# A change to a kernel

A Trainium2 kernel in Tile. Each change is traced through the code before it is run; then its result is given, and at the end why.

## The inputs

From the reference program:

~~~python
kernel_name = 'mk_flamingo_gated_d2_seqx_r4_ec4d10'
~~~

The reference program's inputs, by name, type and shape:

~~~text
x: float32 [4, 1024, 256]
ctx_1024: float32 [4, 77, 256]
mask_BxSxS2_bk0: bool [4, 1024, 77]
mask_1x1xSxS2_bk0: bool [1, 1, 1024, 77]
g_xattn: float32 [2]
g_ffn: float32 [2]
L0_xattn_Wq: float32 [256, 256]
L0_xattn_Wk: float32 [256, 256]
L0_xattn_Wv: float32 [256, 256]
L0_ffn_A: float32 [6, 100, 16]
L0_ffn_B: float32 [6, 16, 256]
L0_ffn_w_gate: float32 [256, 6]
L0_ffn_wt_w: float32 [256, 256]
L0_ffn_wt_b: float32 [256]
L0_ffn_wd_w: float32 [256, 256]
L0_ffn_wd_b: float32 [256]
L0_ffn_scale: float32 [1]
L1_xattn_Wv: float32 [16, 16]
L1_xattn_Wk: float32 [16, 16]
L1_xattn_Wq: float32 [16, 16]
L1_xattn_Wo: float32 [256, 256]
L1_xattn_bo: float32 [256]
L1_ffn_g_info: float32 [12, 2, 256]
L1_ffn_W_qkv: float32 [256, 768]
L1_ffn_W_proj: float32 [256, 256]
L1_ffn_b_proj: float32 [256]
~~~

## The kernel

This version passes the check below. Parts that the changes do not touch are left out, as marked.

~~~python
import math
from contextlib import ExitStack
import concourse.bass as bass
import concourse.tile as tile
from concourse import bass_isa, mybir
from concourse._compat import with_exitstack
from concourse.masks import make_identity
F32 = mybir.dt.float32
U8 = mybir.dt.uint8
BF16 = mybir.dt.bfloat16
AF = mybir.ActivationFunctionType
ALU = mybir.AluOpType
AX = mybir.AxisListType
PSUM = bass.MemoryType.PSUM
P = 128
B, S, C, S2 = 4, 1024, 256, 77
T = S // P
H, D, G, J = 16, 16, 4, 4
E, L = 6, 100
REG = 5
NQ = S + REG
CH = 512
LEAD = 12
EPS = 1e-5
ORDERED = ("PE", "DVE", "Activation", "Pool")
BIG = 2.0**100
EXP_ZERO = math.log(2.0**-126)
LOG_EPS = math.log(2.0**-23)
def bc(ap, axis, n):
    ap = ap.unsqueeze(axis)
    shape = list(ap.shape)
    shape[axis] = n
    return ap.to_broadcast(shape)
def drain(gen):
    for _ in gen:
        pass
class Plan:
    GAP = 200
    def __init__(self):
        self.work, self.size = [], {}
    def add(self, run, weights, after=(), take=(), give=()):
        self.work.append((run, weights, [a for a in after if a is not None], take, give))
        return len(self.work) - 1
    def run(self):
        n = len(self.work)
        end, where = [0] * n, [None] * n
# ... lines 47 to 49 left out
        for i, (_, _, after, _, give) in enumerate(self.work):
# ... lines 51 to 57 left out
        now = {}
        for _ in range(n):
            best = None
            for i in ready:
                _, weights, after, take, _ = self.work[i]
                at = 0
                for name in take:
                    if len(ring[name]) >= self.size[name]:
# ... lines 66 to 68 left out
                        at = max(at, freed[key])
# ... lines 70 to 95 left out
def block_kernel(ctx: ExitStack, tc: tile.TileContext, t_in: dict, out: bass.AP):
    nc = tc.nc
    pe, ve, se, gp = nc.tensor, nc.vector, nc.scalar, nc.gpsimd
    keep = ctx.enter_context(tc.tile_pool(name="keep", bufs=1))
    X = [keep.tile([P, T, C], F32, name=f"x{b}", tag=f"x{b}") for b in range(B)]
    XT = keep.tile([P, 2, B * S], F32, name="xt_last", tag="xt_last")
# ... lines 102 to 113 left out
    ident = keep.tile([P, P], F32, name="ident", tag="ident")
    make_identity(nc, ident)
    ones = keep.tile([2, P], F32, name="ones", tag="ones")
# ... lines 117 to 122 left out
    tg = keep.tile([P, 4], F32, name="tg", tag="tg")
    se.activation(tg, gates, AF.Tanh)
    w_qkv = keep.tile([P, 2, 3, C], F32, name="w_qkv", tag="w_qkv")
# ... lines 126 to 131 left out
    w_proj = keep.tile([P, 2, C], F32, name="w_proj", tag="w_proj")
# ... lines 133 to 146 left out
    val = keep.tile([P, B * T], F32, name="val", tag="val")
    gp.tensor_copy(val.rearrange("p (b t) -> p b t", t=T), bc(valid, 1, B))
    off = keep.tile([P, B * T], F32, name="off", tag="off")
# ... lines 150 to 156 left out
    ss_all = keep.tile([P, B * T, H], F32, name="ss_all", tag="ss_all")
    dot_all = keep.tile([P, B * T, H], F32, name="dot_all", tag="dot_all")
    with ExitStack() as abc:
        wts = abc.enter_context(tc.tile_pool(name="wts", bufs=1))
# ... lines 161 to 165 left out
            return ps1.tile(shape, F32, name=name, tag="bank")
# ... lines 167 to 184 left out
        scale = load(wts, "moe_scale", [P, 1], lambda a: a.partition_broadcast(P))
# ... lines 186 to 219 left out
        ps = bank("ps_bt", [P, 2, P])
# ... lines 221 to 224 left out
        ps = bank("ps_bwt", [P, 2, P])
# ... lines 226 to 232 left out
        ps = bank("ps_wall", [P, C])
# ... lines 234 to 239 left out
        ps = bank("ps_av0", [L, P])
# ... lines 241 to 247 left out
        ps = bank("ps_g", [P, P])
        pe.matmul(ps, wk1, wq1, start=True, stop=True)
# ... lines 250 to 282 left out
        ve.tensor_tensor(qgn, qgn, bc(nrm, 2, D), ALU.mult)
        ve.tensor_scalar_mul(qgn, qgn, 1.0 / H)
        w_sim = wts.tile([P, 2, C + H], F32, name="w_sim", tag="w_sim")
        for c in range(2):
            w_c = w_qkv[:, c, 0, :].rearrange("p (h d) -> p h d", d=D)
            ve.tensor_copy(w_sim[:, c, 0:C], w_qkv[:, c, 0, :])
            ve.tensor_tensor(sq, w_c, qgn, ALU.mult)
            ve.tensor_reduce(w_sim[:, c, C : C + H], sq, AX.X, ALU.add)
        setup.close()
        tmp = abc.enter_context(tc.tile_pool(name="tmp", bufs=2))
# ... lines 293 to 295 left out
        PE, DVE, ACT, POOL = "PE", "DVE", "ACT", "POOL"
        plan = Plan()
        plan.size = {
            "bank": 4, "wide": 2, "xn": 4, "xnp": 3, "two": 2, "w": 2, "z": 2, "rows": 2,
            "p1": 3, "pt": 2, "o1": 2, "sq": 1, "s0": 1, "v0n": 1,
# ... lines 301 to 303 left out
        def copy(e, dst, src):
            (se.copy if e == ACT else ve.tensor_copy)(dst, src)
        def scaled(e, dst, src, by):
            if e == ACT:
                se.activation(dst, src, AF.Copy, scale=by)
            else:
                ve.tensor_scalar(dst, src, by, None, ALU.mult)
        def times(e, dst, a, b_):
            (gp if e == POOL else ve).tensor_tensor(dst, a, b_, ALU.mult)
# ... lines 313 to 325 left out
        nm2_all, den2_all = stat("nm2_all", [NTL, H]), stat("den2_all", [NTL, H])
        nm0_all, den0_all = stat("nm0_all", [B]), stat("den0_all", [B])
        def layer_norm(n, b, m, after, reads=(), keep_xn=None):
            q, xb, t0 = b * T + 2 * m, X[b], 2 * m
# ... lines 330 to 339 left out
            def shifts(_):
                ve.scalar_tensor_tensor(shift, mv[:, :, 0], -1.0, rstd, ALU.mult, ALU.mult)
            def norm(e):
                to = got["xn"] = (
                    tmp.tile([P, 2, C], F32, name="xn", tag="xn", bufs=plan.size["xn"])
                    if keep_xn
                    else tmp.tile([P, 2, C], F32, name="xnp", tag="xnp", bufs=plan.size["xnp"])
                )
                for i in range(2):
                    src = xb[:, t0 + i, :]
                    if e == ACT:
                        se.activation(
                            to[:, i, :], src, AF.Identity, bias=shift[:, i : i + 1], scale=rstd[:, i : i + 1]
                        )
                    else:
                        ve.tensor_scalar(
                            to[:, i, :], src, mv[:, i, 0:1], rstd[:, i : i + 1], ALU.subtract, ALU.mult
                        )
            def turn(_):
                ps = got["ps"] = bank("ps_xt", [P, 2, 2 * P])
                for i in range(2):
                    for c in range(2):
                        pe.transpose(ps[:, c, i * P : i * P + P], got["xn"][:, i, c * P : c * P + P], ident)
            def out_(e):
                at = b * S + t0 * P
                copy(e, XT[:, :, at : at + 2 * P], got["ps"])
# ... lines 366 to 373 left out
        def first_layer(b):
            xb, xt = X[b], XT[:, :, b * S : b * S + S]
# ... lines 376 to 378 left out
            halves = []
            for h in range(2):
                def score(_, h=h):
                    if h not in got and "s" not in got:
                        got["s"] = tmp.tile([S2, S], F32, name="s0", tag="s0", bufs=1)
# ... lines 384 to 394 left out
                i1 = plan.add(
                    score,
                    {PE: 1770},
                    xts[2 * h : 2 * h + 2] + (halves[-1:] if h else []),
# ... lines 399 to 402 left out
                halves.append(plan.add(out_, both(585, 685), [i1], give=[("bank", i1)]))
            def mask(_):
                ve.copy_predicated(got["s"], mask0[:, b, :], tiny.to_broadcast([S2, S]))
                ve.tensor_reduce(nmax, got["s"], AX.X, ALU.max, negate=True)
            def exps(_):
                se.activation(got["s"], got["s"], AF.Exp, bias=nmax, accum_out=den)
            def value(_):
                ve.reciprocal(den, den)
                v = got["v"] = tmp.tile([S2, C], F32, name="v0n", tag="v0n", bufs=1)
                ve.tensor_scalar(v, v0[:, b, :], den, tg[:S2, 0:1], ALU.mult, ALU.mult)
            i2 = plan.add(mask, {DVE: 2600}, halves)
            i3 = plan.add(exps, {ACT: 1150}, [i2])
            i4 = plan.add(value, {DVE: 600}, [i3], take=["v0n"])
            done = []
            for m in range(T // 2):
# ... lines 418 to 422 left out
                def add_(_, m=m):
                    x2 = xb[:, 2 * m : 2 * m + 2, :]
                    ve.tensor_tensor(x2, x2, got["o", m], ALU.add)
                i5 = plan.add(weigh0, {PE: 900}, [i4], take=["bank"], give=[("s0", s_at), ("v0n", i4)])
                done.append(plan.add(add_, {DVE: 690}, [i5], give=[("bank", i5)]))
            return done, xts, halves
        def experts(b, g, after, reads):
            xb, xt = X[b], XT[:, :, b * S + g * N : b * S + g * N + N]
# ... lines 431 to 435 left out
            def ranks(_):
                two = act.tile([P, 2, N], F32, name="two", tag="two", bufs=plan.size["two"])
                got["xbt"], got["own"] = two[:, 0, :], two[:, 1, :]
# ... lines 439 to 441 left out
            def ranks_out(e):
                copy(e, got["xbt"], got["ps"])
            def gates_(_):
                ps = got["psg"] = bank("ps_g", [P, GT, E])
                for i in range(GT):
                    pe.transpose(ps[:, i, :], got["xbt"][0:E, i * P : i * P + P], ident[0:E, 0:E])
            def first_of(_):
                ps = got["psg"]
                ve.tensor_reduce(top, ps, AX.X, ALU.max)
                ve.tensor_tensor(pick, ps, bc(top, 2, E), ALU.is_equal)
                ve.tensor_tensor(pick, pick, bc(first, 1, GT), ALU.mult)
                ve.tensor_reduce(top, pick, AX.X, ALU.max)
                ve.tensor_tensor(pick, pick, bc(top, 2, E), ALU.is_equal)
            def spread(_):
                r = got["rows"] = rows_of[rows_taken[0] % plan.size["rows"]]
                rows_taken[0] += 1
                gp.tensor_copy(
                    r[:, :, 32:P].rearrange("p t (e r) -> p t e r", e=E), bc(pick, 3, 16)
                )
            def own_turn(_):
                ps = got["pso"] = bank("ps_own", [P, GT, P])
                for i in range(GT):
                    pe.transpose(ps[:, i, :], got["rows"][:, i, :], ident)
            def own_out(e):
                copy(e, got["own"], got["pso"].rearrange("p t n -> p (t n)"))
            def keep_own(e):
                times(e, got["xbt"], got["xbt"], got["own"])
            def logits(_):
# ... lines 470 to 472 left out
                w = act.tile([P, 2, N], F32, name="w", tag="w", bufs=plan.size["w"])
                got["a"] = w[:, 0, 0 : GT * L].rearrange("p (t l) -> p t l", l=L)
                got["at"], got["um"] = w[0:L, 1, :], w[:, 0, :]
            def greatest_(_):
                ve.tensor_reduce(nmax, got["psl"], AX.X, ALU.max, negate=True)
            def exps(_):
                for i in range(GT):
                    se.activation(
# ... lines 481 to 486 left out
            def inverse(_):
                ve.reciprocal(den, den)
            def normal(e):
                times(e, got["a"], got["a"], bc(den, 2, L))
            def a_turn(_):
                ps = got["psa"] = bank("ps_at", [L, GT, P])
                for i in range(GT):
                    pe.transpose(ps[:, i, :], got["a"][:, i, :], ident)
            def a_out(e):
                copy(e, got["at"], got["psa"].rearrange("l t n -> l (t n)"))
            def back(_):
                ps = got["psu"] = bank("ps_u", [P, N])
                pe.matmul(ps, a_val, got["at"], start=True, stop=True)
            def back_out(_):
                times(DVE, got["um"], got["psu"], got["own"])
# ... lines 502 to 519 left out
            for m in range(GT // 2):
                def outputs(_, m=m):
                    y = got["y", m] = bank("ps_y", [P, 2, C])
                    for i in range(2):
                        tok = slice((2 * m + i) * P, (2 * m + i + 1) * P)
                        for c in range(2):
                            pe.matmul(y[:, i, :], xt[:, c, tok], wd_t[:, c, :], start=c == 0, stop=False)
                        pe.matmul(y[:, i, :], got["um"][:, tok], w_all, start=False, stop=True)
                    got["z", m] = tmp.tile([P, 2, C], F32, name="z", tag="z", bufs=plan.size["z"])
                def z_out(e, m=m):
                    scaled(e, got["z", m], got["y", m], scale)
                def floor(_, m=m):
                    z = got["z", m]
                    low = tmp.tile([P, 2, C], U8, name="low", tag="low", bufs=2)
                    ve.tensor_scalar(low, z, EXP_ZERO, None, ALU.is_lt)
                    ve.copy_predicated(z, low, bc(log_eps.to_broadcast([P, C]), 1, 2))
# ... lines 536 to 538 left out
                def add_(_, m=m):
                    x2 = xb[:, t0 + 2 * m : t0 + 2 * m + 2, :]
                    ve.scalar_tensor_tensor(x2, got["z", m], tg[:, 2:3], x2, ALU.mult, ALU.add)
# ... lines 542 to 548 left out
        def by_heads(b, m, after, reads):
            xb = X[b]
            n4, xt_at, _ = layer_norm(2, b, m, [after], reads)
            def bias_out(_):
                x2 = xb[:, 2 * m : 2 * m + 2, :]
                gp.tensor_tensor(x2, x2, bc(bo, 1, 2), ALU.add)
            biased_at = plan.add(bias_out, {POOL: 1270}, [n4])
            users, done = [], []
            for t in (2 * m, 2 * m + 1):
                q, at = b * T + t, b * S + t * P
                xt = XT[:, :, at : at + P]
                nmax, den = nm2_all[:, q, :], den2_all[:, q, :]
                got = {}
                halves = []
                for c in range(2):
                    def score(_, c=c, t=t, xt=xt, got=got):
                        if c == 0:
                            got["p"] = act.tile([P, H, S2], F32, name="p1", tag="p1", bufs=plan.size["p1"])
                        ps = got[c] = ps2.tile([P, 2, 512], F32, name="ps_e", tag="wide")
                        for r in range(2):
                            pe.matmul(
                                ps[:, r, 0 : J * S2], ident_h, bc(bias1[:, t, :], 1, J), start=True, stop=False
# ... lines 571 to 579 left out
                    def greatest_(_, c=c, got=got, nmax=nmax):
                        ve.tensor_reduce(
                            nmax[:, 8 * c : 8 * c + 8].rearrange("p (r j) -> p r j", r=2),
                            got[c][:, :, 0 : J * S2].rearrange("p r (j k) -> p r j k", k=S2),
                            AX.X,
# ... lines 585 to 587 left out
                    def exps(_, c=c, got=got, nmax=nmax, den=den):
                        for i in range(2 * J):
                            r, j = divmod(i, J)
                            h = 8 * c + i
                            se.activation(
# ... lines 593 to 607 left out
                    halves.append(plan.add(exps, {ACT: 2450}, [i2], give=[("wide", i1)]))
                    users.append(i1)
                def inverse(_, den=den):
                    ve.reciprocal(den, den)
                def normal(e, got=got, den=den):
                    times(e, got["p"], got["p"], bc(den, 2, S2))
                i3 = plan.add(inverse, {DVE: 240}, halves)
                i4 = plan.add(normal, {POOL: 2250}, [i3])
                turned = []
                for g in range(G):
                    def turn(_, g=g, got=got):
                        if g == 0:
                            got["pt"] = act.tile([S2, H, P], F32, name="pt", tag="pt", bufs=plan.size["pt"])
                        ps = got["t", g] = bank("ps_pt", [S2, J, P])
                        for j in range(J):
                            pe.transpose(ps[:, j, :], got["p"][:, J * g + j, :], ident)
                    def turn_out(e, g=g, got=got):
                        copy(e, got["pt"][:, J * g : J * g + J, :], got["t", g])
                    i5 = plan.add(
# ... lines 627 to 629 left out
                        take=["bank"] if g else ["bank", "pt"],
# ... lines 631 to 635 left out
                def weigh1(_, got=got):
                    ps = got["o_ps"] = bank("ps_av", [P, 2, P])
                    for e in range(2):
                        for i in range(2):
                            for j in range(J):
                                h = 8 * e + 2 * j + i
                                pe.matmul(
                                    ps[32 * j : 32 * j + 32, e, :],
                                    v1[:, b, h, :],
                                    got["pt"][:, h, :],
# ... lines 646 to 648 left out
                    got["o"] = tmp.tile([P, 2, P], F32, name="o1", tag="o1", bufs=plan.size["o1"])
                def weigh_out(e, got=got):
                    copy(e, got["o"], got["o_ps"])
# ... lines 652 to 655 left out
                def add_(_, t=t, got=got):
                    x1 = xb[:, t, :]
                    ve.scalar_tensor_tensor(x1, got["y"], tg[:, 1:2], x1, ALU.mult, ALU.add)
                i6 = plan.add(weigh1, {PE: 1100}, turned, take=["bank", "o1"], give=[("pt", pt_at)])
# ... lines 660 to 664 left out
            q, at = b * T + 2 * m, b * S + 2 * m * P
            def queries(_):
                ps = got["q"] = ps2.tile([P, 2, 512], F32, name="ps_q", tag="wide")
                for i in range(2):
                    for c in range(2):
                        pe.matmul(
                            ps[:, i, 0 : C + H],
                            XT[:, c, at + i * P : at + i * P + P],
# ... lines 673 to 676 left out
                got["sq"] = tmp.tile([P, 2, C], F32, name="sq", tag="sq", bufs=plan.size["sq"])
            def square(_):
                se.activation(got["sq"], got["q"][:, :, 0:C], AF.Square)
            def dots(_):
                ve.tensor_copy(dot_all[:, q : q + 2, :], got["q"][:, :, C : C + H])
            def sums_(_):
                ve.tensor_reduce(
                    ss_all[:, q : q + 2, :].rearrange("p t h -> p (t h)"),
                    got["sq"].rearrange("p i (h d) -> p (i h) d", d=D),
                    AX.X,
                    ALU.add,
                )
            i1 = plan.add(queries, {PE: 2000}, [xt_at], take=["wide", "sq"])
            i2 = plan.add(square, {ACT: 600}, [i1], give=[("wide", i1)])
            i3 = plan.add(dots, {DVE: 190}, [i1], give=[("wide", i1)])
            i4 = plan.add(sums_, {DVE: 690}, [i2], give=[("sq", i1)])
            for i in range(2):
                def power(_, i=i):
                    ss = ss_all[:, q + i, :]
                    gp.tensor_tensor(ss, ss, mhalf.to_broadcast([P, H]), ALU.pow)
                plan.add(power, {POOL: 2720}, [i4])
        for b in range(B):
            done, _, reads = first_layer(b)
            for g in range(2):
                done2, users = experts(b, g, done, reads)
                for i in range(2):
                    by_heads(b, 2 * g + i, done2[i], users)
        ctx.enter_context(tc.manual_schedule(engines={getattr(mybir.EngineType, e) for e in ORDERED}))
        with tc.manual_schedule():
            plan.run()
# ... lines 707 to 745 stand in the diff
            for k in range(3):
# ... lines 747 to 830 stand in the diff
        gp.affine_select(
            by_group, by_group, [[32, G], [REG, J], [0, D]], ALU.is_ge, 0.0, base=REG - 1, channel_multiplier=-1
        )
        by_group = half5.rearrange("p (g j) r -> p g j r", g=G)
        gp.affine_select(
# ... lines 836 to 856 stand in the diff
        for h in range(2):
            ps = rbank("ps_rs", [P, CH])
            for g in range(G):
                pe.matmul(
                    ps[32 * g : 32 * g + 32, :],
                    qr[:, g, :],
                    KT[(b * G + g) % SLOTS][:, h * CH : h * CH + CH],
                    start=True,
                    stop=True,
                )
# ... lines 867 to 880 stand in the diff
                t = t4 * T // 2 + i
# ... lines 882 to 904 stand in the diff
        yield
    greatest = {}
    def maxima(u, k, js):
        t, h = divmod(k, 2)
        c, i = divmod(t, T // 2)
        if i == 0 and (u, c) not in greatest:
            greatest[u, c] = work.tile([P, J, T // 2, 2], F32, name="nm")
        nm = greatest[u, c]
        for j in js:
            r = slice(32 * j, 32 * j + 32)
            ps = rbank("ps_m", [P, CH])
            pe.matmul(
                ps, QT[u % SLOTS][r, t * P : t * P + P], KT[u % SLOTS][r, h * CH : h * CH + CH], start=True, stop=True
            )
            ve.tensor_reduce(nm[:, j, i, h : h + 1], ps, AX.X, ALU.max, negate=True)
    def maxima_end(u, c):
        n = T // 2
        nm = greatest.pop((u, c))
        least = work.tile([P, J, n], F32, name="nm1")
        ve.tensor_tensor(least, nm[:, :, :, 0], nm[:, :, :, 1], ALU.min)
        yield
        ps = rbank("ps_n", [J * n, P])
        pe.transpose(ps, least.rearrange("p j t -> p (j t)"), ident)
        nmt = work.tile([J * n, P], F32, name="nmt")
        ve.tensor_copy(nmt, ps)
        nc.sync.dma_start(out=QT[u % SLOTS][0:P:32, c * CH : c * CH + CH], in_=nmt)
        yield
    outs, sums = {}, {}
    def scores(u, ch, t, js, p):
        for j in js:
            r = slice(32 * j, 32 * j + 32)
            ps = rbank("sc", [P, CH])
            pe.matmul(
                ps, KT[u % SLOTS][r, t * P : t * P + P], QT[u % SLOTS][r, ch * CH : ch * CH + CH], start=True, stop=True
            )
# ... lines 940 to 962 stand in the diff
            sums[b] = work.tile([P, P], F32, name="sums")
        nc.sync.dma_start(out=sums[b][J * T * g : J * T * (g + 1), :], in_=o[0:P:32, :])
        for j in range(J):
            h = g * J + j
            at = h % 8 * D
            nc.sync.dma_start(out=outs[b][at : at + D, h // 8, :], in_=o[32 * j + 1 : 32 * j + 1 + D, :])
    def finish(b):
# ... lines 970 to 994 stand in the diff
        e, rows = g // 2, slice(64 * (g % 2), 64 * (g % 2) + 64)
        o, part = outs[b], sums[b][32 * g : 32 * g + 32, :]
        ve.reciprocal(part, part)
# ... lines 998 to 1005 stand in the diff
        gp.tensor_tensor(both, both, reg_out[b][rows, e, :], ALU.add)
        if g == G - 2:
            rest = slice(64, P)
            gp.memset(o[rest, e, :], 0.0)
            gp.tensor_copy(o[rest, e, 0:REG], reg_out[b][rest, e, :])
# ... lines 1011 to 1020 stand in the diff
        ps = rbank("ps_t", [P, n, P])
        for i in range(n):
            pe.transpose(ps[:, i, :], raw[NU - 1][:, c * CH + i * P : c * CH + i * P + P], ident)
        by_head = ps.rearrange("p i (j r) -> p i j r", r=2 * D)
        rs = work.tile([P, n, J], F32, name="rs")
        ve.reciprocal(rs, by_head[:, :, :, 0])
        if c == 0:
            ve.tensor_scalar_mul(rs[0:REG, 0, :], rs[0:REG, 0, :], 0.5)
        on = work.tile([P, n, P], F32, name="on", bufs=1)
        ve.tensor_tensor(
            on.rearrange("p i (j r) -> p i j r", r=2 * D), by_head, bc(rs, 3, 2 * D), ALU.mult
        )
        yield
        ps = rbank("ps_b", [P, n, P])
        for i in range(n):
            pe.transpose(ps[:, i, :], on[:, i, :], ident)
        se.copy(dst[:, c * CH : c * CH + C], ps[:, 0:2, :])
        (ve.tensor_copy if c else se.copy)(dst[:, c * CH + C : c * CH + CH], ps[:, 2:4, :])
        yield
    def first_part(t):
        ps = rbank("ps_o", [P, C])
        pe.matmul(ps, outs[B - 1][:, 1, t * P : t * P + P], w_proj[:, 1, :], start=True, stop=False)
        return ps
    def last_part(t, ps, o):
        b = B - 1
        pe.matmul(ps, o[:, t * P : t * P + P], w_pad, start=False, stop=True)
        x = X[b]
        ve.scalar_tensor_tensor(x[:, t, :], ps, tg[:, 3:4], x[:, t, :], ALU.mult, ALU.add)
        if t < T - 2 and t % 2:
            nc.sync.dma_start(
                out=out[b, (t - 1) * P : (t + 1) * P].rearrange("(t p) c -> p t c", p=P),
                in_=x[:, t - 1 : t + 1, :],
            )
        if t >= T - 2:
            (nc.scalar if t % 2 else nc.sync).dma_start(out=out[b, t * P : t * P + P], in_=x[:, t, :])
# ... lines 1056 to 1085 stand in the diff
            plan([at - 5, at - 4], maxima_end(u, c))
    end = 16 * NU
    last_o = last.tile([P, S], F32, name="last_o", tag="last_o")
    halves = [divided(c, last_o) for c in range(2)]
    before = None
    for k in range(-LEAD, end + 1):
        now = None
        um, km = divmod(k + LEAD, 16)
        attends = 0 <= k < end
        if attends:
# ... lines 1096 to 1123 stand in the diff
    assert not extra
    half = T // 2
    last_part(0, first_part(0), last_o)
    next(halves[1])
    for t in (1, 2):
        last_part(t, first_part(t), last_o)
    next(halves[1])
    last_part(3, first_part(3), last_o)
    begun = [first_part(t) for t in range(half, T)]
    for t in range(half, T):
        last_part(t, begun[t - half], last_o)
def _constants(np):
    p = np.arange(P)
    valid = np.ones((P, T), np.float32)
    valid[:REG, 0] = 0.0
    gather = np.zeros((P, G, H), np.float32)
    spread = np.zeros((H, G, P), np.float32)
    for g in range(G):
        for j in range(J):
            gather[32 * j, g, J * g + j] = 1.0
            spread[J * g + j, g, 32 * j : 32 * j + 32] = 1.0
    return {
        "valid": valid,
        "sel_gather": gather,
        "sel_spread": spread,
# ... lines 1149 to 1152 left out
def _by_head(np, w):
    out = np.zeros((H, 2 * D, C), w.dtype)
    out[:, D:, :] = w.reshape(H, D, C)
    return out.reshape(G, J * 2 * D, C)
def _laid_out(np, i):
    return {
# ... lines 1159 to 1181 left out
        "w_qkv": i["L1_ffn_W_qkv"].reshape(C, 3, G, J * D).transpose(0, 2, 1, 3).reshape(C, G, 3 * J * D),
        "w_proj": _by_head(np, i["L1_ffn_W_proj"]),
        "b_proj": i["L1_ffn_b_proj"].reshape(1, C),
    }
def kernel(**inputs):
# ... lines 1187 to 1197 left out
    out = nc.dram_tensor("out_0", (B, S, C), F32, kind="ExternalOutput").ap()
# ... lines 1199 to 1202 left out
~~~

## The check

Each version is built for the chip and then run in the instruction-level simulator with its race detector on. The run must end, and the outputs must be finite and agree with the reference within bounds. A version can fail by a data race, a semaphore race, a deadlock, NaN or inf, wrong values, a read of memory that it has not written, or a refusal by the build. The simulator fills memory that was never written with NaN and refuses most reads of bytes that still belong to an earlier tile. Tile gives a tile its slot at its first write; tiles of one tag take their slots in the order in which the code first writes them, while other ready work may be reordered; a deadlock over slots is found when the kernel is built. The race detector takes semaphore waits and drains, with what follows from them, as order. Queue order serves between TensorE's matmuls and transposes, except in the row-tile case below; on another engine it does not order a compute instruction's write after an earlier compute instruction's read, whatever the distance. It also counts as data races, when nothing orders them, two engines on one PSUM bank and 32-partition quadrant, reads included; two matmuls from different row tiles of one tiling mode into one bank and quadrant; and two Pool instructions in which different Q7 cores both read or both write the same 16 partitions, the cores being counted from each operand's start partition. A wait on an engine's compute instruction covers its earlier compute instructions. Most reads of SBUF or PSUM bytes last written under another tensor's name are refused, padding included.

## Change 1, to the kernel above

~~~diff
--- before.py
+++ after.py
@@ -707,39 +707,39 @@
     last = ctx.enter_context(tc.tile_pool(name="last", bufs=1))
     work = ctx.enter_context(tc.tile_pool(name="work", bufs=2))
     dram = ctx.enter_context(tc.tile_pool(name="dram", bufs=1, space=bass.MemoryType.DRAM))
-    ps_r = ctx.enter_context(tc.tile_pool(name="ps_r", bufs=7, space=PSUM))
-    ps_a = ctx.enter_context(tc.tile_pool(name="ps_a", bufs=1, space=PSUM))
+    ps_r = ctx.enter_context(tc.tile_pool(name="ps_r", bufs=8, space=PSUM))
     def rbank(name, shape):
         return ps_r.tile(shape, F32, name=name, tag="rbank")
     NT, NU, SLOTS = B * T, B * G, 4
     KT = [last.tile([P, S], F32, name=f"kt{i}", tag=f"kt{i}") for i in range(SLOTS)]
     QT = [last.tile([P, S], F32, name=f"qt{i}", tag=f"qt{i}") for i in range(SLOTS)]
-    V = [last.tile([P, T, H, D + 1], F32, name=f"v{i}", tag=f"v{i}") for i in range(2)]
+    NV = T * H * (D + 1)
+    V_all = [last.tile([P, NV + 15], F32, name=f"v{i}", tag=f"v{i}") for i in range(2)]
+    V = [v[:, 0:NV].rearrange("p (t h d) -> p t h d", t=T, h=H) for v in V_all]
     QR = [last.tile([P, G, 2 * D], F32, name=f"qr{i}", tag=f"qr{i}") for i in range(2)]
-    av = ps_a.tile([P, CH], F32, name="av", tag="av")
     cls_d = dram.tile([2, 3, B * S], F32, name="cls_d", tag="cls_d")
     rinv_d = [dram.tile([H, S], F32, name=f"rinv_d{b}", tag=f"rinv_d{b}") for b in range(B)]
     def project(b, e, s, queue=nc.sync):
         flat = work.tile([P, S], F32, name="flat", bufs=2)
-        for n in range(0, S, C):
-            ps = rbank("ps_qk", [P, C])
+        for n in range(0, S, CH):
+            ps = rbank("ps_qk", [P, CH])
             for c in range(2):
                 pe.matmul(
                     ps,
                     w_qkv[:, c, s, e * P : e * P + P],
-                    XT[:, c, b * S + n : b * S + n + C],
+                    XT[:, c, b * S + n : b * S + n + CH],
                     start=c == 0,
                     stop=c == 1,
                 )
-            se.copy(flat[:, n : n + C], ps)
-            if n < S - C:
+            se.copy(flat[:, n : n + CH], ps)
+            if n + CH < S:
                 yield
         for gl in range(2):
             dst = (KT if s else QT)[(b * G + 2 * e + gl) % SLOTS]
             for j in range(J):
                 at = (gl * J + j) * D
                 queue.dma_start(out=dst[32 * j + D : 32 * j + 2 * D, :], in_=flat[at : at + D, :])
-        yield
+            yield
     def classes(u, queues=(nc.sync, nc.sync)):
         b = u // G
         for s, dst in enumerate((QT[u % SLOTS], KT[u % SLOTS])):
@@ -747,84 +747,93 @@
                 if k or s == 0 and u >= SLOTS:
                     queues[s].dma_start(out=dst[k:P:32, :], in_=bc(cls_d[s, k, b * S : b * S + S], 0, J))
     def values(b):
-        for t in range(T):
-            ps = rbank("ps_v", [P, C])
-            at = b * S + t * P
-            for c in range(2):
-                pe.matmul(ps, XT[:, c, at : at + P], w_qkv[:, c, 2, :], start=c == 0, stop=c == 1)
-            se.copy(V[b % 2][:, t, :, 1 : 1 + D], ps.rearrange("p (h d) -> p h d", d=D))
+        for t in range(0, T, 2):
+            ps = rbank("ps_v", [P, 2, C])
+            for i in range(2):
+                at = b * S + (t + i) * P
+                for c in range(2):
+                    pe.matmul(ps[:, i, :], XT[:, c, at : at + P], w_qkv[:, c, 2, :], start=c == 0, stop=c == 1)
+            se.copy(V[b % 2][:, t : t + 2, :, 1 : 1 + D], ps.rearrange("p i (h d) -> p i h d", d=D))
             yield
-    for i in range(2):
-        ve.memset(KT[i], 1.0)
-        ve.memset(QT[i], 0.0)
-    ve.memset(av, 0.0)
-    gp.memset(V[0][:, :, :, 0], 1.0)
-    rows3 = last.tile([NT, 2, 3, P], F32, name="rows3", tag="rows3")
-    gp.memset(rows3[:, 0, 0, :], 0.0)
-    gp.memset(rows3[:, 1, 0, :], 1.0)
-    drain(project(0, 0, 1, nc.scalar))
-    drain(project(0, 0, 0))
-    ve.tensor_tensor(dot_all, dot_all, ss_all, ALU.mult)
-    sim = last.tile([P, NT], F32, name="sim", tag="sim")
-    ve.tensor_reduce(sim, dot_all, AX.X, ALU.add)
-    ends = last.tile([P, 2], F32, name="ends", tag="ends")
-    cand = last.tile([P, 2, NT], F32, name="cand", tag="cand")
-    ve.tensor_tensor(cand[:, 0], sim, off, ALU.add)
-    ve.tensor_tensor(cand[:, 1], off, sim, ALU.subtract)
-    ve.tensor_reduce(ends, cand, AX.X, ALU.max)
-    value = values(0)
-    ps = rbank("ps_e", [2, P])
-    pe.transpose(ps, ends, ident)
-    next(value)
-    end2 = last.tile([2, 1], F32, name="end2", tag="end2")
-    ve.tensor_reduce(end2, ps, AX.X, ALU.max)
-    diag = last.tile([2, 2], F32, name="diag", tag="diag")
-    ve.tensor_scalar(diag, ident[0:2, 0:2], end2, None, ALU.mult)
-    ps = rbank("ps_far", [P, 2])
-    pe.matmul(ps, ones, diag, start=True, stop=True)
-    far = last.tile([P, 2], F32, name="far", tag="far")
-    ve.tensor_copy(far, ps)
-    span = last.tile([P, 1], F32, name="span", tag="span")
-    ve.tensor_tensor(span, far[:, 0:1], far[:, 1:2], ALU.add)
-    ve.reciprocal(span, span)
-    ve.tensor_scalar(sim, sim, far[:, 1:2], span, ALU.add, ALU.mult)
-    pos = last.tile([P, NT], F32, name="pos", tag="pos")
-    ve.scalar_tensor_tensor(pos, sim, 0.9, val, ALU.is_gt, ALU.mult)
-    neg = last.tile([P, NT], F32, name="neg", tag="neg")
-    ve.tensor_tensor(neg, val, pos, ALU.subtract)
-    next(value)
-    ps = rbank("ps_c", [NT, 2, P])
-    pe.transpose(ps[:, 0, :], pos, ident)
-    pe.transpose(ps[:, 1, :], neg, ident)
-    ve.tensor_scalar(rows3[:, 0, 1, :], ps[:, 1, :], -1.0, 1.0, ALU.mult, ALU.add)
-    se.activation(rows3[:, 1, 1, :], ps[:, 1, :], AF.Copy, scale=-BIG)
-    ve.tensor_copy(rows3[:, 0, 2, :], ps[:, 1, :])
-    se.activation(rows3[:, 1, 2, :], ps[:, 0, :], AF.Copy, scale=-BIG)
-    for s, queue in enumerate((nc.sync, nc.scalar)):
-        queue.dma_start(out=cls_d[s].rearrange("k (t n) -> t k n", n=P), in_=rows3[:, s])
-    classes(0, (nc.sync, nc.scalar))
-    drain(value)
-    for i in range(2, SLOTS):
-        gp.memset(KT[i], 1.0)
-        gp.memset(QT[i], 0.0)
-    gp.memset(V[1][:, :, :, 0], 1.0)
-    for i in range(2):
-        gp.memset(QR[i], 0.0)
-    rmul = last.tile([P, 1], F32, name="rmul", tag="rmul")
-    radd = last.tile([P, 1], F32, name="radd", tag="radd")
-    own = last.tile([P, H, D], F32, name="own", tag="own")
-    half5 = last.tile([P, H, REG], F32, name="half5", tag="half5")
+    with tc.manual_schedule(engines={mybir.EngineType.SP}):
+        for i in range(2):
+            ve.memset(KT[i], 1.0)
+            ve.memset(QT[i], 0.0)
+        gp.memset(V[0][:, :, :, 0], 1.0)
+        gp.memset(V_all[0][:, NV:], 0.0)
+        rows3 = last.tile([NT, 2, 3, P], F32, name="rows3", tag="rows3")
+        gp.memset(rows3[:, 0, 0, :], 0.0)
+        gp.memset(rows3[:, 1, 0, :], 1.0)
+        keys, queries = project(0, 0, 1, nc.scalar), project(0, 0, 0)
+        for gen in (keys, keys, queries, queries):
+            next(gen)
+        ve.tensor_tensor(dot_all, dot_all, ss_all, ALU.mult)
+        sim = last.tile([P, NT], F32, name="sim", tag="sim")
+        ve.tensor_reduce(sim, dot_all, AX.X, ALU.add)
+        ends = last.tile([P, 2], F32, name="ends", tag="ends")
+        cand = last.tile([P, 2, NT], F32, name="cand", tag="cand")
+        ve.tensor_tensor(cand[:, 0], sim, off, ALU.add)
+        ve.tensor_tensor(cand[:, 1], off, sim, ALU.subtract)
+        ve.tensor_reduce(ends, cand, AX.X, ALU.max)
+        value = values(0)
+        ps = rbank("ps_e", [2, P])
+        pe.transpose(ps, ends, ident)
+        next(value)
+        end2 = last.tile([2, 1], F32, name="end2", tag="end2")
+        ve.tensor_reduce(end2, ps, AX.X, ALU.max)
+        diag = last.tile([2, 2], F32, name="diag", tag="diag")
+        ve.tensor_scalar(diag, ident[0:2, 0:2], end2, None, ALU.mult)
+        ps = rbank("ps_far", [P, 2])
+        pe.matmul(ps, ones, diag, start=True, stop=True)
+        far = last.tile([P, 2], F32, name="far", tag="far")
+        ve.tensor_copy(far, ps)
+        span = last.tile([P, 1], F32, name="span", tag="span")
+        ve.tensor_tensor(span, far[:, 0:1], far[:, 1:2], ALU.add)
+        ve.reciprocal(span, span)
+        ve.tensor_scalar(sim, sim, far[:, 1:2], span, ALU.add, ALU.mult)
+        pos = last.tile([P, NT], F32, name="pos", tag="pos")
+        ve.scalar_tensor_tensor(pos, sim, 0.9, val, ALU.is_gt, ALU.mult)
+        neg = last.tile([P, NT], F32, name="neg", tag="neg")
+        ve.tensor_tensor(neg, val, pos, ALU.subtract)
+        next(value)
+        ps = rbank("ps_c", [NT, 2, P])
+        pe.transpose(ps[:, 0, :], pos, ident)
+        pe.transpose(ps[:, 1, :], neg, ident)
+        ve.tensor_scalar(rows3[:, 0, 1, :], ps[:, 1, :], -1.0, 1.0, ALU.mult, ALU.add)
+        se.activation(rows3[:, 1, 1, :], ps[:, 1, :], AF.Copy, scale=-BIG)
+        ve.tensor_copy(rows3[:, 0, 2, :], ps[:, 1, :])
+        se.activation(rows3[:, 1, 2, :], ps[:, 0, :], AF.Copy, scale=-BIG)
+        for s, queue in enumerate((nc.sync, nc.scalar)):
+            queue.dma_start(out=cls_d[s].rearrange("k (t n) -> t k n", n=P), in_=rows3[:, s])
+        classes(0, (nc.sync, nc.scalar))
+        drain(value)
+        drain(keys)
+        drain(queries)
+        classes(1)
+        for i in range(2, SLOTS):
+            gp.memset(KT[i], 1.0)
+            gp.memset(QT[i], 0.0)
+        gp.memset(V[1][:, :, :, 0], 1.0)
+        gp.memset(V_all[1][:, NV:], 0.0)
+        for i in range(2):
+            gp.memset(QR[i], 0.0)
+    rmul = last.tile([P, J, REG], F32, name="rmul", tag="rmul")
+    radd = last.tile([P, J, REG], F32, name="radd", tag="radd")
+    own = last.tile([P, J, D], F32, name="own", tag="own")
     half = last.tile([P, REG], F32, name="half", tag="half")
     def constants():
-        gp.memset(rmul, 1.0)
+        gp.memset(rmul, 0.0)
         gp.memset(radd, 0.0)
         for j in range(J):
-            gp.memset(rmul[32 * j : 32 * j + 3, :], 0.0)
-            gp.memset(radd[32 * j : 32 * j + 3, :], 1.0)
-            gp.memset(radd[32 * j : 32 * j + 2, :], 0.0)
-        gp.memset(own, 1.0)
+            gp.memset(rmul[32 * j : 32 * j + 32, j, :], 1.0)
+            gp.memset(rmul[32 * j : 32 * j + 3, j, :], 0.0)
+            gp.memset(radd[32 * j : 32 * j + 3, j, :], 1.0)
+            gp.memset(radd[32 * j : 32 * j + 2, j, :], 0.0)
+        own16 = work.tile([P, H, D], F32, name="own16", tag="rinv", bufs=1)
+        half5 = work.tile([P, H, REG], F32, name="half5", tag="pt_r", bufs=1)
+        gp.memset(own16, 1.0)
         gp.memset(half5, 0.5)
-        by_group = own.rearrange("p (g j) d -> p g j d", g=G)
+        by_group = own16.rearrange("p (g j) d -> p g j d", g=G)
         gp.affine_select(
             by_group, by_group, [[-32, G], [-REG, J], [0, D]], ALU.is_ge, 0.0, base=0, channel_multiplier=1
         )
@@ -836,21 +845,15 @@
             by_group, by_group, [[-32, G], [-REG, J], [-1, REG]], ALU.is_equal, 0.0, base=0, channel_multiplier=1
         )
         ve.tensor_reduce(half, half5.rearrange("p h r -> p r h"), AX.X, ALU.add)
+        ve.tensor_reduce(own, own16.rearrange("p (g j) d -> p j d g", g=G), AX.X, ALU.add)
         yield
     reg_out = {}
     def registers(b):
         qr = QR[b % 2]
         for g in range(G):
-            for j in range(J):
-                r = slice(32 * j, 32 * j + 32)
-                gp.tensor_scalar(
-                    qr[r, g, j * REG : j * REG + REG],
-                    QT[(b * G + g) % SLOTS][r, 0:REG],
-                    rmul[r],
-                    radd[r],
-                    ALU.mult,
-                    ALU.add,
-                )
+            q = qr[:, g, 0 : J * REG].rearrange("p (j r) -> p j r", r=REG)
+            gp.tensor_tensor(q, bc(QT[(b * G + g) % SLOTS][:, 0:REG], 1, J), rmul, ALU.mult)
+            gp.tensor_tensor(q, q, radd, ALU.add)
         yield
         nm = work.tile([P, 2], F32, name="nm_r")
         sc = []
@@ -867,14 +870,14 @@
             ve.tensor_reduce(nm[:, h : h + 1], ps, AX.X, ALU.max, negate=True)
             sc.append(ps)
         ve.tensor_tensor(nm[:, 0:1], nm[:, 0:1], nm[:, 1:2], ALU.min)
-        p = work.tile([P, S], F32, name="p_r", bufs=1)
+        p = work.tile([P, S], F32, name="p_r", tag="rinv", bufs=1)
         den = work.tile([P, 2], F32, name="den_r")
         for h in range(2):
             se.activation(p[:, h * CH : h * CH + CH], sc[h], AF.Exp, bias=nm[:, 0:1], accum_out=den[:, h : h + 1])
         yield
         ve.tensor_tensor(den[:, 0:1], den[:, 0:1], den[:, 1:2], ALU.add)
         ve.reciprocal(den[:, 0:1], den[:, 0:1])
-        pt = work.tile([P, T, P], F32, name="pt_r", bufs=1)
+        pt = work.tile([P, T, P], F32, name="pt_r", tag="pt_r", bufs=1)
         for t4 in range(2):
             ps = rbank("ps_rt", [P, T // 2, P])
             for i in range(T // 2):
@@ -882,23 +885,36 @@
                 pe.transpose(ps[:, i, :], p[:, t * P : t * P + P], ident)
             se.copy(pt[:, t4 * T // 2 : (t4 + 1) * T // 2, :], ps)
             yield
-        ps = rbank("ps_ra", [P, H, D])
+        ps = rbank("ps_ra", [P, J, D])
         for t in range(T):
-            pe.matmul(ps, pt[:, t, :], V[b % 2][:, t, :, 1 : 1 + D], start=t == 0, stop=t == T - 1)
-        mine = work.tile([P, H, D], F32, name="mine_r", bufs=1)
+            for g in range(G):
+                r = slice(32 * g, 32 * g + 32)
+                pe.matmul(
+                    ps[r],
+                    pt[:, t, r],
+                    V[b % 2][:, t, g * J : g * J + J, 1 : 1 + D],
+                    start=t == 0,
+                    stop=t == T - 1,
+                )
+        mine = work.tile([P, J, D], F32, name="mine_r", bufs=1)
         ve.scalar_tensor_tensor(
-            mine.rearrange("p h d -> p (h d)"),
-            ps.rearrange("p h d -> p (h d)"),
+            mine.rearrange("p j d -> p (j d)"),
+            ps.rearrange("p j d -> p (j d)"),
             den[:, 0:1],
-            own.rearrange("p h d -> p (h d)"),
+            own.rearrange("p j d -> p (j d)"),
             ALU.mult,
             ALU.mult,
         )
         yield
         ps = rbank("ps_ro", [P, 2, REG])
-        for e in range(2):
+        for g in range(G):
+            r, at = slice(32 * g, 32 * g + 32), 64 * (g % 2)
             pe.matmul(
-                ps[:, e, :], mine[:, 8 * e : 8 * e + 8, :].rearrange("p h d -> p (h d)"), half, start=True, stop=True
+                ps[at : at + 64, g // 2, :],
+                mine[r].rearrange("p j d -> p (j d)"),
+                half[r],
+                start=True,
+                stop=True,
             )
         reg_out[b] = work.tile([P, 2, REG], F32, name="o_r")
         ve.tensor_copy(reg_out[b], ps)
@@ -940,23 +956,31 @@
             p[j] = work.tile([P, CH], F32, name="p", bufs=8)
             se.activation(p[j], ps, AF.Exp)
     raw = {}
-    def weigh(u, ch, t, p):
+    def weigh(u, ch, t, p, spare):
         b, g = divmod(u, G)
+        ps = rbank("av", [P, CH])
         for j in range(J):
-            pe.matmul(
-                av[32 * j : 32 * j + D + 1, :], V[b % 2][:, t, g * J + j, :], p[j], start=t == 0, stop=t == T - 1
-            )
-        if t < T - 1:
-            return
-        if ch == 0:
+            at = (t * H + g * J + j) * (D + 1)
+            pe.matmul(ps[32 * j : 32 * j + 32, :], V_all[b % 2][:, at : at + 32], p[j], start=True, stop=True)
+        if (ch, t) == (0, 0):
             raw[u] = work.tile([P, S], F32, name="raw")
         o = raw[u]
-        if (u, ch) == (NU - 1, 1):
-            se.copy(o[:, CH : CH + C], av[:, 0:C])
-            ve.tensor_copy(o[:, CH + C : S], av[:, C:CH])
+        to = o[:, ch * CH : ch * CH + CH]
+        if spare:
+            halves = 2 if (u, ch, t) == (NU - 1, 1, T - 1) else 1
+            for h in range(halves):
+                n = slice(h * CH // halves, (h + 1) * CH // halves)
+                if t == 0:
+                    ve.tensor_copy(to[:, n], ps[:, n])
+                else:
+                    ve.tensor_tensor(to[:, n], to[:, n], ps[:, n], ALU.add)
+        elif t == 0:
+            se.copy(to, ps)
         else:
-            ve.tensor_copy(o[:, ch * CH : ch * CH + CH], av)
-        if ch == 0 or u == NU - 1:
+            part = work.tile([P, CH], F32, name="part", bufs=3)
+            se.copy(part, ps)
+            gp.tensor_tensor(to, to, part, ALU.add)
+        if (ch, t) != (1, T - 1) or u == NU - 1:
             return
         if g == 0:
             outs[b] = work.tile([P, 2, S], F32, name="o")
@@ -970,25 +994,27 @@
         o = outs.pop(b)
         ve.reciprocal(sums[b], sums[b])
         nc.sync.dma_start(out=rinv_d[b].rearrange("h (t n) -> (h t) n", n=P), in_=sums[b])
-        for e in range(2):
-            rinv = work.tile([P, S], F32, name="rinv", bufs=1)
-            nc.sync.dma_start(out=rinv, in_=bc(rinv_d[b][8 * e : 8 * e + 8], 1, D))
-            gp.tensor_tensor(o[:, e, :], o[:, e, :], rinv, ALU.mult)
+        rinv = work.tile([P, S], F32, name="rinv", tag="rinv", bufs=1)
+        nc.sync.dma_start(out=rinv, in_=bc(rinv_d[b][0:8], 1, D))
+        yield
+        gp.tensor_tensor(o[:, 0, :], o[:, 0, :], rinv, ALU.mult)
+        rinv = work.tile([P, S], F32, name="rinv", tag="rinv", bufs=1)
+        nc.sync.dma_start(out=rinv, in_=bc(rinv_d[b][8:H], 1, D))
+        yield
+        gp.tensor_tensor(o[:, 1, :], o[:, 1, :], rinv, ALU.mult)
         both = o[:, :, 0:REG]
         gp.tensor_scalar(both, both, 0.5, None, ALU.mult)
         gp.tensor_tensor(both, both, reg_out.pop(b), ALU.add)
         yield
-        for t in range(T):
-            ps = rbank("ps_o", [P, C])
-            for e in range(2):
-                pe.matmul(ps, o[:, e, t * P : t * P + P], w_proj[:, e, :], start=e == 0, stop=e == 1)
-            x = X[b]
-            ve.scalar_tensor_tensor(x[:, t, :], ps, tg[:, 3:4], x[:, t, :], ALU.mult, ALU.add)
-            if t % 2:
-                nc.sync.dma_start(
-                    out=out[b, (t - 1) * P : (t + 1) * P].rearrange("(t p) c -> p t c", p=P),
-                    in_=x[:, t - 1 : t + 1, :],
-                )
+        for t in range(0, T, 2):
+            ps = rbank("ps_o", [P, 2, C])
+            for i in range(2):
+                for e in range(2):
+                    at = (t + i) * P
+                    pe.matmul(ps[:, i, :], o[:, e, at : at + P], w_proj[:, e, :], start=e == 0, stop=e == 1)
+            x2 = X[b][:, t : t + 2, :]
+            ve.scalar_tensor_tensor(x2, ps, tg[:, 3:4], x2, ALU.mult, ALU.add)
+            nc.sync.dma_start(out=out[b, t * P : t * P + 2 * P].rearrange("(t p) c -> p t c", p=P), in_=x2)
             yield
     def finish_unit(g):
         b = B - 1
@@ -998,8 +1024,9 @@
         nc.sync.dma_start(
             out=rinv_d[b][J * g : J * g + J].rearrange("h (t n) -> (h t) n", n=P), in_=part
         )
-        rinv = work.tile([P, S], F32, name="rinv", bufs=1)
+        rinv = work.tile([P, S], F32, name="rinv", tag="rinv", bufs=1)
         nc.sync.dma_start(out=rinv[rows], in_=bc(rinv_d[b][J * g : J * g + J], 1, D))
+        yield
         gp.tensor_tensor(o[rows, e, :], o[rows, e, :], rinv[rows], ALU.mult)
         both = o[rows, e, 0:REG]
         gp.tensor_scalar(both, both, 0.5, None, ALU.mult)
@@ -1011,10 +1038,13 @@
         yield
     def first_heads():
         x, o = X[B - 1], outs[B - 1]
-        for t in range(T):
-            ps = rbank("ps_o", [P, C])
-            pe.matmul(ps, o[:, 0, t * P : t * P + P], w_proj[:, 0, :], start=True, stop=True)
-            ve.scalar_tensor_tensor(x[:, t, :], ps, tg[:, 3:4], x[:, t, :], ALU.mult, ALU.add)
+        for t in range(0, T, 2):
+            ps = rbank("ps_o", [P, 2, C])
+            for i in range(2):
+                at = (t + i) * P
+                pe.matmul(ps[:, i, :], o[:, 0, at : at + P], w_proj[:, 0, :], start=True, stop=True)
+            x2 = x[:, t : t + 2, :]
+            ve.scalar_tensor_tensor(x2, ps, tg[:, 3:4], x2, ALU.mult, ALU.add)
             yield
     def divided(c, dst):
         n = CH // P
@@ -1056,30 +1086,34 @@
     def biased(b):
         gp.tensor_tensor(X[b], X[b], bc(b_proj, 1, T), ALU.add)
         yield
-    def classes2(u, n=2):
-        for i in range(n):
+    def classes2(u):
+        for i in range(2):
             classes(u + i)
         yield
     extra = {}
     def plan(steps, gen):
         for k in steps:
             extra.setdefault(k, []).append(gen)
-    plan([-12], classes2(1, 1))
     plan([-6], constants())
     for b in range(B):
         k = 64 * b
         if b:
-            plan([k - 30, k - 29, k - 27, k - 26], project(b, 0, 1))
-            plan([k - 25, k - 23, k - 22, k - 21], project(b, 0, 0))
-            plan([k - 20], classes2(b * G))
-            plan([k - 19, k - 18, k - 17, k - 15, k - 14, k - 13, k - 11, k - 10], values(b))
-        plan([k + 1, k + 2, k + 3, k + 5] if b else range(-12, -8), project(b, 1, 1))
-        plan([k + 6, k + 7, k + 9, k + 10] if b else range(-8, -4), project(b, 1, 0))
-        plan([k + 11 if b else -4], classes2(b * G + 2))
-        plan([k + 13, k + 15, k + 18, k + 19, k + 21, k + 22], registers(b))
-        plan([k + 22], biased(b))
+            plan([k - 31, k - 29, k - 28], project(b, 0, 1))
+            plan([k - 27, k - 25, k - 24], project(b, 0, 0))
+            plan([k - 23], classes2(b * G))
+            plan([k - 21, k - 19, k - 17, k - 15], values(b))
+        plan([k + 1, k + 3, k + 4] if b else [-12, -10, -9], project(b, 1, 1))
+        plan([k + 5, k + 7, k + 8] if b else [-8, -6, -5], project(b, 1, 0))
+        plan([k + 9 if b else -4], classes2(b * G + 2))
+        plan([k + 16, k + 18, k + 21, k + 22, k + 24, k + 26], registers(b))
+        plan([k + 29], biased(b))
         if b < B - 1:
-            plan([k + 72, k + 87, k + 89, k + 90, k + 91, k + 93, k + 94, k + 95, k + 97], finish(b))
+            plan([k + 69, k + 74, k + 79, k + 81, k + 83, k + 87, k + 89], finish(b))
+        else:
+            plan([k + 19, k + 27], finish_unit(0))
+            plan([k + 35, k + 39], finish_unit(1))
+            plan([k + 43, k + 45, k + 47, k + 49], first_heads())
+            plan([k + 51, k + 55], finish_unit(2))
     for u in range(NU):
         for c in range(2):
             at = 16 * u + 8 * c
@@ -1096,28 +1130,17 @@
             u, i = divmod(k, 16)
             ch, t = divmod(i, T)
             now = (u, ch, t, {})
-        if k == end - 40:
-            plan([k], finish_unit(0))
-        if k == end - 28:
-            plan([k], finish_unit(1))
-        if k == end - 20:
-            plan([end - 20, end - 19, end - 18, end - 17, end - 15, end - 14, end - 13, end - 12], first_heads())
-        if k == end - 13:
-            plan([k], finish_unit(2))
         if k == end - 6:
             plan([end - 6, end - 4], halves[0])
         if um < NU:
-            for js, ms in (((0, 1), (2, 3)), ((2, 3), (0, 1))):
-                for j, m in zip(js, ms):
-                    if attends:
-                        scores(*now[:3], [j], now[3])
-                    maxima(um, km, [m])
-                if js[0] == 0 and before is not None:
-                    weigh(*before)
-        else:
-            if attends:
-                scores(*now[:3], range(J), now[3])
-            weigh(*before)
+            for j in range(J):
+                if attends:
+                    scores(*now[:3], [j], now[3])
+                maxima(um, km, [(j + 2) % J])
+        elif attends:
+            scores(*now[:3], range(J), now[3])
+        if before is not None:
+            weigh(*before, um >= NU)
         before = now
         for gen in extra.pop(k, []):
             next(gen, None)
~~~

### Trace

1. Hunks in order.
- H1: `ps_r` goes from 7 to 8 banks; `ps_a` and `av` go; `V_all` gets 15 pad columns, `V` is a view; `project` uses 512 columns and yields once per `gl`.
- H2: `values` does two tiles per bank; the setup sits in a `manual_schedule` for SP; `keys`, `queries` are stepped by hand; `classes(1)` moves in; `rmul`, `radd`, `own` change shape; `own16` takes tag `rinv`, `half5` tag `pt_r`.
- H3: `own` is reduced from `own16`; `qr` is built by two Pool `tensor_tensor`.
- H4: `p_r` joins tag `rinv`.
- H5: `ps_ra` becomes [P, J, D] with column tiles; `ps_ro` is written by four matmuls sliced by `r`.
- H6: `weigh` takes an `rbank` per step and sums in SBUF (`part`, bufs 3).
- H7 to H9: `finish`, `finish_unit`, `first_heads` get new yields and paired tiles.
- H10, H11: new plan steps, new loop order.

2. PSUM space. `ps_r` is 8 slots of one bank, the earlier total being 7 + 1. [P, 512] and [P, 2, 256] in fp32 are 2048 bytes, exactly a bank. SBUF: `part` adds 6 KiB, `p_r` sharing `rinv` returns 4 KiB, `half5` leaves `last` and `own` shrinks. Growth is about 1 KiB; the total cannot be formed.

3. `project`. Yields: after n=0, after gl=0, after gl=1, so three, matching the three plan steps. The second `next` copies n=512 and issues the gl=0 DMAs. In the setup `keys, keys, queries, queries` hold both `flat` slots; `drain(keys)` and `drain(queries)` release them before `project(0, 1, 1)` at step -12 asks for a third. `classes(1)` writes rows `k:P:32` of slot 1 after its memsets and after `cls_d` is written. No cycle shows here.

4. `values`. In one bank, i=0 runs c=0 (start) and c=1, then i=1 starts. The second start clears bits only, after group 0 has ended, and the data stay. Four yields, four plan steps. For b=1 the first write at step 43 goes to V[1]; for b=2, V[0] is written from step 107, long after batch 0's last `weigh` at step 64 and `registers(0)` at 26.

5. `weigh` operand. NV = 8·16·17 = 2176. Last trip t=7, h=15: at = 127·17 = 2159, end 2191 = NV + 15, in bounds. The pad is written by `gp.memset(V_all[0][:, NV:], 0.0)` and its twin; column 0 by the memset of 1.0; the rest by `values`. The read at t=7 stays within t=7 and the pad; earlier reads spill into tile t+1, all written by step k-15. The four matmuls use K=128 and differ in column tile only, filling all 128 partitions, so the whole-bank copy reads written bytes. Rows 17 to 31 of each group hold the next head's finite values. In `divided` they are scaled and meet `w_pad`, whose definition is left out.

6. `weigh` summation. t=0 copies, t>0 adds: per (u, ch) eight terms, as the former accumulation gave. `gp.tensor_tensor(to, to, part, ALU.add)` has every operand in SBUF, starting at partition 0. The bank is read by ScalarE alone, or by VectorE alone when `spare`. `spare` turns true at k+12 ≥ 256, mid-unit; both branches add into the same `to`, and Tile orders the Pool and VectorE accesses to it.

7. `qr`. `rmul[32j+3:32j+32, j, :]` is 1 and zero elsewhere, so block j keeps only head j's rows; `radd` is 1 at row 32j+2 of block j. This equals the old per-slice result, with zeros written where the memset had left zeros. Columns 20 to 31 keep the memset. Units 4b to 4b+3 are in QT slots by step k+9; slot 0 is overwritten from k+37. The read at k+16 falls between.

8. `own`. `own16[p, g, j, d]` is 1 where 32g+5j ≤ p ≤ 32g+5j+4; summing over g leaves the mask of p's own group. `ps_ra[r]` holds group g's four heads, K=128, and each g starts in its own quadrant, so the four starts at t=0 leave each other's bits alone. `mine` is right.

9. Tag `rinv`, one slot, in write order: `own16` (-6, released there); `p_r` of b=0 at step 18, last read at 22; `rinv` at 69, read at 74, again 74, read at 79; `p_r` of b=1 at 82. For b=3 (k=192): `finish(2)` writes at 197 and 202, reads at 207; `p_r` at 210. `finish_unit(0)` writes `rinv` at 211 on SP, while `p_r` is read by transposes at 213 and 214. That DMA waits. Do those transposes need a later SP DMA? The DMA of `maxima_end(13, 1)` (at=216, second step 212) comes after it in the code, but it is first read by scores at step 216. TensorE at 213 and 214 needs chunk 0 of unit 13, sent at step 204. `p_r` is released, that DMA continues. Even with SP in code order this closes.

10. `ps_ro`. One tile, one bank, four matmuls, by hand:
- g=0: `mine[0:32]`, `half[0:32]`, output partitions 0–63, columns 0–4.
- g=1: rows 32–63, output 64–127, columns 0–4.
- g=2: rows 64–95, output 0–63, columns 5–9.
- g=3: rows 96–127, output 64–127, columns 5–9.
Each has K=32, M=64: one tiling mode, four row tiles. The Trainium skill, TensorE: Matmul & The Clock Gate, says the row of the tile position is the operands' start partition, so g=0 sits at row 0 and g=2 at row 64. Both write quadrants 0 and 1 of the same bank; g=1 and g=3 both write quadrants 2 and 3. The Trainium skill, PSUM — Partial Sum Buffer, says different row tiles may not reach one bank together, software must separate them, and the error was measured at four or more columns; here there are five. Disjoint columns do not help, since the unit is bank and quadrant. What orders g=0 and g=2? The loop is bare `pe.matmul` calls with `start=True, stop=True`, no wait or drain between them. All inputs are ready at once, and Tile gives two TensorE instructions queue order only, which the check rejects across row tiles. The removed version read all 128 rows in both matmuls. `scores` and `maxima` slice by row too, but take a fresh `rbank` per j. The conflict stands, first at `registers(0)`'s sixth step, k=26. The values themselves are right: the second start clears only bits.

11. Remaining plan counts. `registers` has its yields met by six steps. `finish` yields 3 + 4 = 7 for seven steps; `finish(b)` at k+69 follows the last `weigh` at k+64. `first_heads` has four for four, at 235 onward, after `finish_unit(1)` ends at 231. `finish_unit(g)` begins at 211, 227, 243, after units 12, 13, 14 close at 208, 224, 240. The `sc` banks of `registers` are filled and read inside one step.

12. Weighing. A build refusal over SBUF space or a slot deadlock under SP ordering is possible, but no printed line shows one; step 9 closed the nearest cycle. The `ps_ro` matmuls of step 10 are two row tiles into one bank and quadrant on every schedule, met in batch 0. The version should build and then fail with a data race reported there.

Verdict before the run: it fails with a data race (chance of passing: 7 in 100).

### Result

The version failed with a data race.

~~~text
PsumBankConflict: PSUM bank conflict (core 0): PE WRITE(ps_ro_6298) and the earlier PE WRITE(ps_ro_6298) both use PSUM bank 2, partitions 0-31, and nothing orders them: the earlier instruction is PE instruction #2581 and engine PE is only synchronized with PE instructions through #2570. PSUM collision: two Tensor Engine matmuls from different row tiles (stationary operands at SBUF partitions 0 and 64, tiling mode 32x64) write the same PSUM bank quadrant (partitions 0-63 and 0-63) without ordering. The PE array runs different row tiles of one tiling mode concurrently; on trn2 this is NRT error 1004 (PSUM_COLLISION) at 4 or more fp32 columns per matmul and silently wrong sums at 1-2 columns.
Prior Instruction I-6299 :  PE Matmult wait:S[DVE_49]>=1142 out=[dt.float32@ps_ro_6298_set:[[10, 64], [1, 5]]] in=[dt.float32@half_5009_set:[[5, 32], [1, 5]], dt.float32@mine_r_6226_set:[[64, 32], [1, 64]]] start_tensor_calc=True stop_tensor_calc=True tile_size=(32, 64) tile_position=(0, 0) 
Current Instruction I-6301 :  PE Matmult out=[dt.float32@ps_ro_6298_set+5:[[10, 64], [1, 5]]] in=[dt.float32@half_5009_set+320:[[5, 32], [1, 5]], dt.float32@mine_r_6226_set+4096:[[64, 32], [1, 64]]] start_tensor_calc=True stop_tensor_calc=True tile_size=(32, 64) tile_position=(64, 0) 
~~~

## Trying a fix

Step 10 found this fault: I-6299 and I-6301 are its g=0 and g=2, at tile positions (0, 0) and (64, 0), both writing partitions 0-63 of bank 2. The pair g=1 and g=3 repeats it. Each `g // 2` needs its own bank.

~~~diff
--- before.py
+++ after.py
@@ -907,9 +907,9 @@
         )
         yield
-        ps = rbank("ps_ro", [P, 2, REG])
+        ps = [rbank(f"ps_ro{e}", [P, REG]) for e in range(2)]
         for g in range(G):
             r, at = slice(32 * g, 32 * g + 32), 64 * (g % 2)
             pe.matmul(
-                ps[at : at + 64, g // 2, :],
+                ps[g // 2][at : at + 64, :],
                 mine[r].rearrange("p j d -> p (j d)"),
                 half[r],
@@ -918,5 +918,6 @@
             )
         reg_out[b] = work.tile([P, 2, REG], F32, name="o_r")
-        ve.tensor_copy(reg_out[b], ps)
+        for e in range(2):
+            ve.tensor_copy(reg_out[b][:, e, :], ps[e])
         yield
     greatest = {}
~~~

Two live tiles hold two different banks; within each, the two row tiles write disjoint quadrants, and the copies cover both halves of `reg_out[b]`. The step takes two of eight `rbank` slots, both freed by its own copies, so a slot deadlock is unlikely. The main risk is a later fault that was hidden, such as Pool operands starting at partition 64 in `finish_unit(1)` beside the new Pool sums in `weigh`. Chance of passing: 77 in 100.

The patched version passed the check.

The pass confirms that the first fault is gone and that the Pool accesses named in the forecast raised none. The patch cures it: row tiles that still share a bank now write different quadrants (not run on a chip). It takes a second `rbank` slot and two copies in place of one. Copying out the e=0 half before g=2 would order the pairs instead; this is untried.

## Why change 1 failed

The rule is in the Trainium skill, PSUM — Partial Sum Buffer: different row tiles may not reach one bank and quadrant at once, whatever the columns. Before the change both `ps_ro` matmuls read all 128 rows, so they were one row tile, for which queue order is enough.

On a chip the fault would be expected too (not run): the page measured error 1004 at four or more fp32 columns, and these matmuls write five.

The trace in hindsight. Step 10 decided it. Two side numbers are off, and neither bears on the verdict. Step 2 missed that `mine_r` shrinks from 1024 to 256 bytes a partition, so the growth is nearer half a KiB. Step 7's k+37 is only the first step of `project(b + 1, 0, 0)`; by step 3's own count its first DMA into a `QT` slot is issued at its second step, k+39. The runs settle step 12's doubts: the build refused nothing over SBUF space and found no slot cycle, and the patched version ran to its end, which agrees with step 9's close. The g=1 and g=3 pair of step 10 was not reported; the patched version separates it too. Step 5 rested on the left-out definition of `w_pad`, and step 2 could not form the SBUF total.

To carry over. When a change slices a matmul's operands by partition so that K falls below 128, list each matmul's row tile beside its output bank and quadrant. Two matmuls from different row tiles of one tiling mode that share a bank and quadrant need more than queue order between them, even on disjoint columns.
